# A change to a kernel

A Trainium2 kernel in raw Bass for eight cores. Each change is traced through the code before it is run; then its result is given, and at the end why.

## The inputs

From the reference program:

~~~python
kernel_name = 'mk_prb_d1_jaxref_1024_c130fe'
def setup_inputs(seed: int = 0):
    np.random.seed(seed)
    _w = jnp.asarray
    def _L0_attn_setup():
        import jax, jax.numpy as jnp
        import numpy as np
        import math
        DIM = 1024
        THETA = 10000.0
        def rope_cos_sin(seq_len, dim, dtype=jnp.float32):
            inv = 1.0 / THETA ** (jnp.arange(0, dim, 2, dtype=jnp.float32) / dim)
            t = jnp.arange(seq_len, dtype=jnp.float32)
            ang = jnp.outer(t, inv)
            return (jnp.cos(ang).astype(dtype), jnp.sin(ang).astype(dtype))
        def apply_rotary(x, cos, sin):
            B, S, D = x.shape
            xr = x[..., 0::2]
            xi = x[..., 1::2]
            or_ = xr * cos - xi * sin
            oi_ = xr * sin + xi * cos
            return jnp.stack([or_, oi_], axis=-1).reshape(B, S, D)
        key = jax.random.key(seed)
        ks = jax.random.split(key, 5)
        B, S, D = (4, 2048, DIM)
        x = jax.random.normal(ks[0], (B, S, D), dtype=jnp.float32)
        s = 1.0 / math.sqrt(D)
        wq = jax.random.normal(ks[1], (D, D), dtype=jnp.float32) * s
        wk = jax.random.normal(ks[2], (D, D), dtype=jnp.float32) * s
        wv = jax.random.normal(ks[3], (D, D), dtype=jnp.float32) * s
        wo = jax.random.normal(ks[4], (D, D), dtype=jnp.float32) * s
        return {'x': x, 'wq': wq, 'wk': wk, 'wv': wv, 'wo': wo}
    _L0_attn_in = _L0_attn_setup()
    def _L0_ffn_setup():
        import jax, jax.numpy as jnp
        import numpy as np
        HIDDEN = 1024
        N_ROUTED = 16
        N_SHARED = 2
        TOP_K = 2
        MID_R = HIDDEN // 4
        MID_S = HIDDEN // 2
        key = jax.random.key(seed)
        ks = jax.random.split(key, 8)
        s = 0.02
        return {'x': jax.random.normal(ks[0], (2, 1024, HIDDEN), dtype=jnp.float32), 'router_w': jax.random.normal(ks[1], (HIDDEN, N_ROUTED), dtype=jnp.float32) * s, 'wg_r': jax.random.normal(ks[2], (N_ROUTED, HIDDEN, MID_R), dtype=jnp.float32) * s, 'wu_r': jax.random.normal(ks[3], (N_ROUTED, HIDDEN, MID_R), dtype=jnp.float32) * s, 'wd_r': jax.random.normal(ks[4], (N_ROUTED, MID_R, HIDDEN), dtype=jnp.float32) * s, 'wg_s': jax.random.normal(ks[5], (N_SHARED, HIDDEN, MID_S), dtype=jnp.float32) * s, 'wu_s': jax.random.normal(ks[6], (N_SHARED, HIDDEN, MID_S), dtype=jnp.float32) * s, 'wd_s': jax.random.normal(ks[7], (N_SHARED, MID_S, HIDDEN), dtype=jnp.float32) * s}
    _L0_ffn_in = _L0_ffn_setup()
    _d = {
        "L0_attn_x": _L0_attn_in["x"],
        "L0_attn_wq": _L0_attn_in["wq"],
        "L0_attn_wk": _L0_attn_in["wk"],
        "L0_attn_wv": _L0_attn_in["wv"],
        "L0_attn_wo": _L0_attn_in["wo"],
        "L0_ffn_router_w": _L0_ffn_in["router_w"],
        "L0_ffn_wg_r": _L0_ffn_in["wg_r"],
        "L0_ffn_wu_r": _L0_ffn_in["wu_r"],
        "L0_ffn_wd_r": _L0_ffn_in["wd_r"],
        "L0_ffn_wg_s": _L0_ffn_in["wg_s"],
        "L0_ffn_wu_s": _L0_ffn_in["wu_s"],
        "L0_ffn_wd_s": _L0_ffn_in["wd_s"],
    }
    _x0 = _d["L0_attn_x"]
    _d["L0_attn_x"] = jax.random.normal(jax.random.fold_in(jax.random.key(seed), 1), (8, 4096, 1024), dtype=_x0.dtype)
    del _x0
    return _d
~~~

## The kernel

This version passes the check below. Parts that the changes do not touch are left out, as marked.

~~~python
import math
from contextlib import ExitStack
import numpy as np
import ml_dtypes
import concourse.bass as bass
import concourse.mybir as mybir
from concourse.bass_utils import run_bass_kernel_spmd
F32 = mybir.dt.float32
BF16 = mybir.dt.bfloat16
I32 = mybir.dt.int32
AF = mybir.ActivationFunctionType
ALU = mybir.AluOpType
AX = mybir.AxisListType
BFNP = ml_dtypes.bfloat16
S = 4096
D = 1024
NCH = 8
NE = 16
MID_R = 256
NTT = S // 512
NTOK = S // 128
NRT = 2 * S // 128 + NE - 1
SCALE = 1.0 / 32.0
EPS_LN = 1e-5
EPS_RT = 1e-9
C_ZERO, C_NHALF, C_DESC, C_ROW, C_K, C_T, C_TOK, C_P = 0, 1, 2, 18, 34, 66, 145, 177
NCST = 178
XV, REG, KEEP, END = 16512, 90240, 223360, 229344
class Chain:
    def __init__(self, eng, sem):
        self.eng, self.sem, self.n = eng, sem, 0
    def step(self, inst):
        inst.then_inc(self.sem, 1)
        self.n += 1
    def hold(self):
        self.eng.wait_ge(self.sem, self.n)
def first_plan():
    p = [("N", 0), ("N", 1), ("T", 0), ("N", 2), ("T", 1), ("N", 3), ("T", 2), ("N", 4), ("T", 3),
# ... lines 39 to 47 left out
    for tt in range(2, NTT):
        for m in range(NCH):
            g = 4 * (tt + 1) + m // 2
            if m % 2 == 1 and g + 1 < 4 * min(tt + 2 + m // 7, NTT):
                p.append(("N", g + 1))
            p.append(("GU", tt, m))
            if tt < NTT - 1 and m % 2 == 0:
                p.append(("T", g))
            if tt in (4, 5):
                p.append(("F", 8 * (tt - 4) + m))
            if tt == NTT - 1 and m < 6:
                p.append(("RT", m))
            if m % 2 == 1:
                p.append(("DN", tt - 1, m // 2))
            if tt < NTT - 1 and m % 2 == 1:
                p.append(("R", g))
    p += [("DN", NTT - 1, 0), ("RT", 6), ("DN", NTT - 1, 1), ("RT", 7), ("DN", NTT - 1, 2), ("DN", NTT - 1, 3)]
    return p
def build():
    nc = bass.Bass("TRN2", target_bir_lowering=False)
    root = ExitStack()
    def din(name, shape, dt):
        return nc.dram_tensor(name, shape, dt, kind="ExternalInput").ap()
    def dscr(name, shape, dt):
        return nc.dram_tensor(name, shape, dt).ap()
    x_d = din("x", [S, D], F32)
    wq_d = din("wq", [128, NCH * D], F32)
    wk_d = din("wk", [128, NCH * D], F32)
# ... lines 76 to 87 left out
    out_d = nc.dram_tensor("out", [S + 128, D], F32, kind="ExternalOutput").ap()
    xn_d = dscr("xn_rows", [S + 128, D], BF16)
    q_d = dscr("q_rows", [NTOK, 128, NCH * 128], BF16)
    slot_d = dscr("slots", [128 * NRT, 2], I32)
    def sem(stack, name):
        return stack.enter_context(nc.semaphore(name))
    def sems(stack, name, n):
        return [sem(stack, "%s%d" % (name, i)) for i in range(n)]
    slab = root.enter_context(nc.sbuf_tensor("slab", [128, END - XV], mybir.dt.uint8))
    class Area:
        def __init__(self, at, end):
            self.at, self.end = at, end
        def take(self, name, cols, dt):
            size = -(-cols * (2 if dt == BF16 else 4) // 32) * 32
            t = nc.alloc_sbuf_tensor_at(name, [128, cols], dt, offset=self.at)
            self.at += size
            assert self.at <= self.end, (name, self.at, self.end)
            return t
    keep = Area(KEEP, END)
    sqr = keep.take("squaresS", 3 * 128, BF16)
    ident, ltri, ones = sqr[:, 0:128], sqr[:, 128:256], sqr[:, 256:384]
    rw = keep.take("rwS", NCH * NE, BF16)
    cst = keep.take("cstS", NCST, F32)
# ... lines 111 to 114 left out
    lg_at = keep.at
    lg = keep.take("lgS", NTOK * NE, F32)
    small = keep.take("smallS", 64, F32)
    nc.const_aps.register(F32, 0.0, cst[:, C_ZERO:C_ZERO + 1])
    xv = nc.alloc_sbuf_tensor_at("xvS", [128, 9 * 4096], BF16, offset=XV)
    pall = root.enter_context(nc.psum_tensor("pall", [128, 4096], F32))
    def bank(b):
        return pall[:, b * 512:(b + 1) * 512]
    def bank16(b):
        return bank(b).bitcast(BF16)
    def xnt(tt, c):
        o = (tt + 1) * 4096 + c * 512
        return xv[:, o:o + 512]
    def run_block(tensor, vector, scalar, sync, gpsimd):
        with nc.Block() as block:
            block.tensor(tensor)
            block.vector(vector)
            block.scalar(scalar)
            block.sync(sync)
            block.gpsimd(gpsimd)
    wa_at, wb_at, wvo_at = REG + 65536, REG + 81920, REG + 98304
    stage_at, base_at = REG + 114688, REG + 126976
    def sb_at(name, cols, dt, at):
        return nc.alloc_sbuf_tensor_at(name, [128, cols], dt, offset=at)
# ... lines 139 to 141 left out
    def phase_s():
# ... lines 143 to 148 left out
        wo = sb_at("s_wo", NCH * D, BF16, wb_at)
        xs = [sb_at("s_x%d" % i, D, F32, (wvo_at if i < 4 else wb_at) + 4096 * (i % 4))
              for i in range(8)]
        xs += [sb_at("s_x%d" % (8 + i), D, F32, stage_at + 4096 * i) for i in range(3)]
        xr = [sb_at("s_xr%d" % i, D, BF16, wa_at + 2048 * i) for i in range(8)]
        xr += [sb_at("s_xr%d" % (8 + i), D, BF16, XV + 2048 * i) for i in range(2)]
        th = [sb_at("s_th%d" % i, 512, F32, XV + 4096 + 2048 * i) for i in range(2)]
        dst = [sb_at("s_dst%d" % i, 512, F32, base_at + 2048 * i) for i in range(3)]
        def xb(g):
            return g if g < 8 else 8 + g % 3
        def xrb(g):
            return g if g < 8 else 8 + g % 2
# ... lines 161 to 170 left out
        e16 = [rs.take("s_e%d" % i, 16, F32) for i in range(4)]
        s_c, s_c2 = sem(st, "s_cst"), sem(st, "s_rww")
        s_x, s_xst = sems(st, "s_xl", 11), sems(st, "s_xst", 10)
        s_w = sems(st, "s_wgu", NCH)
        s_wd, s_wv, s_wo, s_kq = sem(st, "s_wdl"), sem(st, "s_wvl"), sem(st, "s_wol"), sem(st, "s_kql")
        s_stat, s_pow, s_norm = sem(st, "s_stat"), sem(st, "s_pow"), sem(st, "s_norm")
        s_tp, s_tev = sem(st, "s_turn"), sem(st, "s_tev")
        s_b1, s_b1e = sem(st, "s_b1"), sem(st, "s_b1e")
        s_g, s_u, s_th, s_h = sem(st, "s_gate"), sem(st, "s_up"), sem(st, "s_tanh"), sem(st, "s_h")
        s_dn, s_dne, s_st = sem(st, "s_dn"), sem(st, "s_dne"), sems(st, "s_store", 3)
        s_own, s_pown = sem(st, "s_own"), sem(st, "s_pown")
        s_abf, s_rank, s_lm, s_ex = sem(st, "s_abf"), sem(st, "s_rank"), sem(st, "s_lm"), sem(st, "s_ex")
        s_pads, s_fill, s_zero = sem(st, "s_pads"), sem(st, "s_fill"), sem(st, "s_zero")
        plan = first_plan()
        gu_no = {p[1:]: i for i, p in enumerate([p for p in plan if p[0] == "GU"])}
        b1_no = {p: i for i, p in enumerate([p for p in plan if p[0] in "RF"])}
        NB1 = len(b1_no)
        def tensor(pe):
            pe.wait_ge(s_c, 32)
            for p in plan:
                if p[0] == "T":
# ... lines 192 to 196 left out
                    for c in range(NCH):
                        mm = pe.matmul(bank16(b)[:, c * 128:c * 128 + 128],
                                       xr[xrb(g)][:, c * 128:c * 128 + 128], ident,
                                       start=True, stop=True, is_transpose=True)
                    mm.then_inc(s_tp, 1)
                elif p[0] == "R":
# ... lines 203 to 226 left out
                elif p[0] == "GU":
# ... lines 228 to 234 left out
                    if q >= 2:
                        pe.wait_ge(s_h, q - 1)
                    for c in range(NCH):
                        mm = pe.matmul(bank(b), wg[:, m * 1024 + c * 128:m * 1024 + c * 128 + 128],
# ... lines 239 to 244 left out
                elif p[0] == "DN":
                    tt, j = p[1:]
                    if tt == 0 and j == 0:
                        pe.wait_ge(s_wd, 16 * NCH)
                    pe.wait_ge(s_h, gu_no[tt, 7] + 1)
                    for h in range(2):
                        d = 8 * tt + 2 * j + h
# ... lines 252 to 258 left out
                        mm.then_inc(s_dn, 1)
                elif p[0] == "RT" and p[1] == 3:
                    pe.wait_ge(s_abf, 1)
                    pe.wait_ge(s_b1e, NB1)
                    pe.matmul(bank(0), ltri, abf[:, :], start=True, stop=False)
                    for t in range(NTOK - 1):
                        n = NTOK - 1 - t
                        src = abf[:, t * NE:(t + 1) * NE].rearrange("p (o e) -> p o e", o=1)
                        pe.matmul(bank(0)[:, (t + 1) * NE:NTOK * NE].rearrange("p (t e) -> p t e", e=NE),
                                  ones, src.to_broadcast([128, n, NE]),
                                  start=False, stop=(t == NTOK - 2))
                    for t in range(NTOK):
                        mm = pe.matmul(bank(1)[:, 0:NE], ones, abf[:, t * NE:(t + 1) * NE],
                                       start=(t == 0), stop=(t == NTOK - 1))
                    mm.then_inc(s_rank, 1)
        def scalar(act):
            act.wait_ge(s_c, 32)
            act.activation(small[:, 60:61], cst[:, C_ZERO:C_ZERO + 1], AF.Tanh)
            for p in plan:
# ... lines 278 to 286 left out
                elif p[0] == "T":
# ... lines 288 to 290 left out
                    act.wait_ge(s_tp, g + 1)
                    act.copy(xv[:, o:o + 4096].rearrange("p (c t) -> p c t", c=NCH)[
                        :, :, (g % 4) * 128:(g % 4) * 128 + 128],
                        bank16(b).rearrange("p (c t) -> p c t", c=NCH)).then_inc(s_tev, 1)
                elif p[0] == "GU":
                    q = gu_no[p[1:]]
                    act.wait_ge(s_g, q + 1)
                    if q >= 2:
                        act.wait_ge(s_h, q - 1)
                    act.activation(th[q % 2][:, :], bank(2 + 2 * (q % 2)), AF.Tanh, scale=0.5
                                   ).then_inc(s_th, 1)
                elif p[0] == "DN":
                    for h in range(2):
                        d = 8 * p[1] + 2 * p[2] + h
                        act.wait_ge(s_dn, d + 1)
                        if d >= 3:
                            act.wait_ge(s_st[d % 3], 16 * (d // 3))
                        act.copy(dst[d % 3][:, :], bank(6 + h)).then_inc(s_dne, 1)
                elif p[0] == "RT" and p[1] == 3:
                    act.wait_ge(s_lm, 1)
                    act.activation(t1[:, :], t1[:, :], AF.Exp)
                    act.activation(v32[3][:, :], v32[3][:, :], AF.Exp).then_inc(s_ex, 1)
        def vector(dve):
            own = Chain(dve, s_own)
            def do(inst):
                own.step(inst)
                own.hold()
            def over_t(v):
                return v.rearrange("p (t o) -> p t o", o=1).to_broadcast([128, NTOK, NE])
            def over_e(v):
                return v.rearrange("p (o e) -> p o e", o=1).to_broadcast([128, NTOK, NE])
            def te(a):
                return a[:, :].rearrange("p (t e) -> p t e", e=NE)
            desc = cst[:, C_DESC:C_DESC + NE]
            tok1 = cst[:, C_TOK:C_TOK + NTOK]
            def best(src, one, m):
                do(dve.reduce_max(m, te(src), AX.X))
                do(dve.tensor_tensor(te(t1), te(src), over_t(m), ALU.is_ge))
                do(dve.tensor_tensor(te(t1), te(t1), over_e(desc), ALU.mult))
                do(dve.reduce_max(v32[2][:, :], te(t1), AX.X))
                do(dve.tensor_tensor(te(one), te(t1), over_t(v32[2][:, :]), ALU.is_equal))
            def route(k):
                own.hold()
                if k == 0:
                    dve.wait_ge(s_norm, NTOK)
                    dve.wait_ge(s_tp, NTOK)
                    dve.wait_ge(s_xst[8], 16 * 12)
                    dve.wait_ge(s_xst[9], 16 * 12)
# ... lines 339 to 409 left out
            for p in plan:
                if p[0] == "N":
                    g = p[1]
                    s, xx = stat[g % 3], xs[xb(g)]
                    dve.wait_ge(s_x[xb(g)], 16 * (1 if g < 8 else (g - 8) // 3 + 1))
                    if g >= 3:
                        dve.wait_ge(s_norm, g - 2)
# ... lines 417 to 433 left out
                elif p[0] == "GU":
                    tt, m = p[1:]
                    q = gu_no[p[1:]]
                    b = 2 + 2 * (q % 2)
                    dve.wait_ge(s_th, q + 1)
                    own.step(dve.scalar_tensor_tensor(th[q % 2][:, :], th[q % 2][:, :], 1.0, bank(b),
                                                      ALU.add, ALU.mult))
                    if tt >= 2 and m == 0:
                        dve.wait_ge(s_dn, 8 * (tt - 1))
                    dve.wait_ge(s_u, q + 1)
                    own.hold()
                    dve.scalar_tensor_tensor(hs[tt % 2][:, m * 512:m * 512 + 512], th[q % 2][:, :], 0.5,
                                             bank(b + 1), ALU.mult, ALU.mult).then_inc(s_h, 1)
                elif p[0] == "RT":
                    if p[1] == 0:
                        dve.wait_ge(s_b1e, NB1)
                    route(p[1])
        def gpsimd(gp):
            pn = 0
            def shared(m):
                gp.dma_start(wg[:, m * 1024:(m + 1) * 1024], wgs_d[m]).then_inc(s_w[m], 16)
                gp.dma_start(wu[:, m * 1024:(m + 1) * 1024], wus_d[m]).then_inc(s_w[m], 16)
            shared(0)
            gp.dma_start(rw[:, :], rw_d).then_inc(s_c2, 16)
            for p in plan:
# ... lines 459 to 471 left out
                elif p[0] == "GU":
                    tt, m = p[1:]
                    q = gu_no[p[1:]]
                    if tt == 0 and m + 4 < NCH:
                        if q:
                            gp.wait_ge(s_g, q)
                        shared(m + 4)
                    elif tt == 1 and m < 4:
                        gp.wait_ge(s_g, q)
                        for k in range(2 * m, 2 * m + 2):
# ... lines 482 to 502 left out
            gp.wait_ge(s_fill, 16)
        def sync(sp):
            def load(g):
                sp.dma_start(xs[xb(g)][:, :], x_d[g * 128:g * 128 + 128, :]).then_inc(s_x[xb(g)], 16)
            load(0)
            sp.dma_start(cst[:, :], cst_d).then_inc(s_c, 16)
            sp.dma_start(sqr[:, :], sq_d).then_inc(s_c, 16)
            for g in range(1, 8):
                load(g)
            for p in plan:
                if p[0] == "N":
                    g = p[1]
                    sp.wait_ge(s_norm, g + 1)
                    if 8 <= g + 3 < NTOK:
                        load(g + 3)
                    sp.dma_start(xn_d[g * 128:g * 128 + 128, :], xr[xrb(g)][:, :]
                                 ).then_inc(s_xst[xrb(g)], 16)
                elif p[0] == "DN":
                    tt, j = p[1:]
                    for h in range(2):
                        d = 8 * tt + 2 * j + h
                        sp.wait_ge(s_dne, d + 1)
                        r = tt * 512 + j * 128
                        sp.dma_start(out_d[r:r + 128, h * 512:h * 512 + 512], dst[d % 3][:, :]
                                     ).then_inc(s_st[d % 3], 16)
            for i in range(8):
                sp.wait_ge(s_xst[i], 16)
            for i in range(2):
                sp.wait_ge(s_xst[8 + i], 16 * 12)
            for i in range(3):
                sp.wait_ge(s_st[i], 16 * len([d for d in range(8 * NTT) if d % 3 == i]))
        run_block(tensor, vector, scalar, sync, gpsimd)
        st.close()
    kall = sb_at("kallS", NTT * 4096, BF16, REG)
    q_first = sb_at("q_first", NCH * 128, BF16, lg_at)
    s_q = sems(root, "ql", 2)
    def phase_p():
        st = ExitStack()
        tab = [sb_at("p_tab%d" % i, 1536, F32, stage_at + 6144 * i) for i in range(2)]
        rot = sb_at("p_rot", 1024, F32, base_at)
        qst = sb_at("p_qst", 1024, BF16, base_at + 4096)
        s_tab, s_qst = sems(st, "p_tab", 2), sem(st, "p_qst")
        s_pair, s_rope, s_v, s_ve = sem(st, "p_pair"), sem(st, "p_rope"), sem(st, "p_v"), sem(st, "p_ve")
        s_own, s_slot, s_back = sem(st, "p_own"), sem(st, "p_slot"), sem(st, "p_back")
        NI = NTT * 4
        pairs = ((0, 1), (2, 3), (6, 7))
# ... lines 549 to 570 left out
        def scalar(act):
            for i in range(NI):
                for h in range(2):
                    act.wait_ge(s_v, 2 * i + h + 1)
                    act.copy(xv[:, i * 1024 + h * 512:i * 1024 + h * 512 + 512], bank(4 + h)
                             ).then_inc(s_ve, 1)
        def vector(dve):
# ... lines 578 to 602 left out
        def gpsimd(gp):
            for n in range(64):
                gp.wait_ge(s_pair, 3 * n // 4 + 1)
                gp.indirect_dma_start(slot_d, bass.IndirectOffsetOnAxis(ap=sidx[:, n:n + 1], axis=0),
                                      rec[:, 2 * n:2 * n + 2], None).then_inc(s_slot, 16)
            gp.wait_ge(s_slot, 16 * 64)
            gp.dma_start(tabl[:, :], slot_d.rearrange("(p t) c -> p (t c)", t=NRT)).then_inc(s_back, 16)
            gp.wait_ge(s_back, 16)
        def sync(sp):
            def table(i):
                sp.dma_start(tab[i % 2][:, :], tab_d[i]).then_inc(s_tab[i % 2], 16)
            table(0)
            table(1)
            for i in range(NI):
                tt, c = i // 4, i % 4
                sp.wait_ge(s_rope, 2 * i + 2)
                if i + 2 < NI:
                    table(i + 2)
                for half in range(2):
                    col = (c + 4 * half) * 128
                    sp.dma_start(q_d[4 * tt:4 * tt + 4, :, col:col + 128].rearrange("t p q -> p t q"),
                                 qst[:, half * 512:half * 512 + 512].rearrange("p (t q) -> p t q", t=4)
                                 ).then_inc(s_qst, 16)
                if i == 3:
                    sp.wait_ge(s_qst, 32 * 4)
                    sp.dma_start(q_first[:, :], q_d[0]).then_inc(s_q[0], 16)
            sp.wait_ge(s_q[0], 16)
            sp.wait_ge(s_qst, 32 * NI)
        run_block(tensor, vector, scalar, sync, gpsimd)
        st.close()
    def phase_a():
        ar = Area(REG + 65536, KEEP)
        sc = ar.take("a_sc", S, F32)
        pr = ar.take("a_pr", S, BF16)
        qb = [q_first, ar.take("a_q1", NCH * 128, BF16)]
        ob = ar.take("a_o", D, F32)
        wgu = [ar.take("a_wgu%d" % i, 2 * NCH * MID_R, BF16) for i in range(2)]
        wdb = [ar.take("a_wd%d" % i, 2 * D, BF16) for i in range(2)]
        xg = [ar.take("a_xg%d" % i, D, BF16) for i in range(2)]
        xgt = ar.take("a_xgt", D, BF16)
        ta = ar.take("a_t", MID_R, F32)
        hh = ar.take("a_h", MID_R, BF16)
        ht = ar.take("a_ht", MID_R, BF16)
        ys = Area(XV + 8 * 8192, REG)
        yb = [ys.take("a_y%d" % i, D, F32) for i in range(2)]
        pt = [ar.take("a_pt%d" % i, 512, BF16) for i in range(3)]
        mx = small[:, 0:8]
        nmx = [small[:, 8 + i:9 + i] for i in range(2)]
        lp = [small[:, 12 + 4 * i:16 + 4 * i] for i in range(2)]
        rl = [small[:, 20 + i:21 + i] for i in range(2)]
        s_x, s_acc = sem(root, "a_xl"), sem(root, "a_acc")
        s_xg, s_wg, s_wd = sems(root, "a_xgl", 2), sems(root, "a_wgl", 2), sems(root, "a_wdl", 2)
        s_qk, s_se, s_mx, s_exp = sem(root, "a_qk"), sem(root, "a_se"), sem(root, "a_mx"), sem(root, "a_exp")
        s_t, s_te, s_av, s_oe, s_rl = sem(root, "a_t_"), sem(root, "a_te"), sem(root, "a_av"), sem(root, "a_oe"), sem(root, "a_rl")
        s_r1, s_r1e, s_r2, s_th, s_h = sem(root, "a_r1"), sem(root, "a_r1e"), sem(root, "a_r2"), sem(root, "a_th"), sem(root, "a_h_")
        s_r3, s_r3e, s_y, s_ye = sem(root, "a_r3"), sem(root, "a_r3e"), sem(root, "a_y_"), sem(root, "a_ye")
        s_own = sem(root, "a_own")
        B0 = 6
        NSTEP = 8 * NTOK + 9
        def stage(n):
            return ((n - B0) // 3, (n - B0) % 3) if n >= B0 else (-1, 0)
        def tensor(pe):
            def weigh(k):
                pe.wait_ge(s_te, k + 1)
                if k % 8 == 0 and k >= 8:
                    pe.wait_ge(s_oe, k // 8)
                for kc in range(4):
                    for h in range(2):
                        o = (4 * (k % 8) + kc) * 1024 + h * 512
                        mm = pe.matmul(bank(4 + h), pt[k % 3][:, kc * 128:kc * 128 + 128],
                                       xv[:, o:o + 512],
                                       start=(k % 8 == 0 and kc == 0), stop=(k % 8 == 7 and kc == 3))
                mm.then_inc(s_av, 1)
            def turn(k):
                pe.wait_ge(s_exp, 4 * (k // 8) + (k % 8) // 2 + 1)
                if k >= 2:
                    pe.wait_ge(s_te, k - 1)
                for kc in range(4):
                    o = (k % 8) * 512 + kc * 128
                    mm = pe.matmul(bank16(2 + k % 2)[:, kc * 128:kc * 128 + 128], pr[:, o:o + 128],
                                   ident, start=True, stop=True, is_transpose=True)
                mm.then_inc(s_t, 1)
            for n in range(NSTEP):
                i, s = n // 8, n % 8
                if i < NTOK:
                    if s == 0:
                        pe.wait_ge(s_q[i % 2], 16 * (i // 2 + 1))
                    if n >= 2:
                        pe.wait_ge(s_se, n - 1)
                    for c in range(NCH):
                        o = s * 4096 + c * 512
                        mm = pe.matmul(bank(n % 2), qb[i % 2][:, c * 128:c * 128 + 128],
                                       kall[:, o:o + 512], start=(c == 0), stop=(c == NCH - 1))
                    mm.then_inc(s_qk, 1)
                if n >= 9 and n < 8 * NTOK:
                    weigh(n - 9)
                if 8 <= n < 8 * NTOK + 8:
                    turn(n - 8)
                if n >= 8 * NTOK:
                    weigh(n - 9)
                t, what = stage(n)
                if what == 0 and 0 <= t <= NRT:
                    if t >= 1:
                        pe.wait_ge(s_r3e, t)
                        pe.wait_ge(s_wd[(t - 1) % 2], 16 * ((t - 1) // 2 + 1))
                        for m in range(2):
                            mm = pe.matmul(bank(7), ht[:, m * 128:m * 128 + 128],
                                           wdb[(t - 1) % 2][:, m * D:m * D + 512],
                                           start=(m == 0), stop=(m == 1))
                        mm.then_inc(s_y, 1)
                    if t < NRT:
                        pe.wait_ge(s_xg[t % 2], 16 * (t // 2 + 1))
                        for c in range(NCH):
                            mm = pe.matmul(bank16(6)[:, c * 128:c * 128 + 128],
                                           xg[t % 2][:, c * 128:c * 128 + 128], ident,
                                           start=True, stop=True, is_transpose=True)
                        mm.then_inc(s_r1, 1)
                elif what == 1 and 0 <= t <= NRT:
                    if t < NRT:
                        pe.wait_ge(s_wg[t % 2], 16 * (t // 2 + 1))
                        pe.wait_ge(s_r1e, t + 1)
                        if t >= 1:
                            pe.wait_ge(s_ye, 2 * t - 1)
                        for c in range(NCH):
                            mm = pe.matmul(bank(7), xgt[:, c * 128:c * 128 + 128],
                                           wgu[t % 2][:, c * 512:(c + 1) * 512],
                                           start=(c == 0), stop=(c == NCH - 1))
                        mm.then_inc(s_r2, 1)
                    if t >= 1:
                        if t < NRT:
                            pe.wait_ge(s_r1e, t + 1)
                        for m in range(2):
                            mm = pe.matmul(bank(6), ht[:, m * 128:m * 128 + 128],
                                           wdb[(t - 1) % 2][:, m * D + 512:m * D + 1024],
                                           start=(m == 0), stop=(m == 1))
                        mm.then_inc(s_y, 1)
                elif what == 2 and 0 <= t < NRT:
                    pe.wait_ge(s_h, t + 1)
                    if t >= 1:
                        pe.wait_ge(s_ye, 2 * t)
                    for m in range(2):
                        mm = pe.matmul(bank16(6)[:, m * 128:m * 128 + 128], hh[:, m * 128:m * 128 + 128],
                                       ident, start=True, stop=True, is_transpose=True)
                    mm.then_inc(s_r3, 1)
        def scalar(act):
            def expo(i, k):
                if k == 0:
                    act.wait_ge(s_mx, i + 1)
                    if i >= 2:
                        act.wait_ge(s_rl, i - 1)
                if i >= 1:
                    act.wait_ge(s_t, 8 * (i - 1) + 2 * k + 2)
                act.activation(pr[:, k * 1024:(k + 1) * 1024], sc[:, k * 1024:(k + 1) * 1024], AF.Exp,
                               bias=nmx[i % 2], accum_out=lp[i % 2][:, k:k + 1]).then_inc(s_exp, 1)
            for n in range(NSTEP):
                i, s = n // 8, n % 8
                t, what = stage(n)
                if s == 0 and 1 <= i <= NTOK:
                    expo(i - 1, 2)
                if s == 1 and 1 <= i <= NTOK:
                    expo(i - 1, 3)
                if what == 0 and 0 <= t <= NRT:
                    if t >= 1:
                        act.wait_ge(s_y, 2 * t - 1)
                        if t >= 3:
                            act.wait_ge(s_acc, 16 * y_done(t - 3))
                        act.copy(yb[(t - 1) % 2][:, 0:512], bank(7)).then_inc(s_ye, 1)
                    if t < NRT:
                        act.wait_ge(s_r1, t + 1)
                        if t >= 1:
                            act.wait_ge(s_r2, t)
                        act.copy(xgt[:, :], bank16(6)).then_inc(s_r1e, 1)
                elif what == 1 and 0 <= t <= NRT:
                    if t < NRT:
                        act.wait_ge(s_r2, t + 1)
                        if t >= 1:
                            act.wait_ge(s_h, t)
                        act.activation(ta[:, :], bank(7)[:, 0:MID_R], AF.Tanh, scale=0.5).then_inc(s_th, 1)
                    if t >= 1:
                        act.wait_ge(s_y, 2 * t)
                        act.copy(yb[(t - 1) % 2][:, 512:1024], bank(6)).then_inc(s_ye, 1)
                if s == 7 and i < NTOK:
                    expo(i, 0)
                    expo(i, 1)
        def vector(dve):
            own = Chain(dve, s_own)
            w_of = tabl[:, :].rearrange("p (t c) -> p t c", c=2)
            for n in range(NSTEP):
                i, s = n // 8, n % 8
                t, what = stage(n)
                if i < NTOK:
                    dve.wait_ge(s_qk, n + 1)
                    if i >= 1:
                        dve.wait_ge(s_exp, 4 * (i - 1) + s // 2 + 1)
                    dve.tensor_scalar(sc[:, s * 512:(s + 1) * 512], bank(n % 2), SCALE, None,
                                      ALU.mult, ALU.max, accum_out=mx[:, s:s + 1]).then_inc(s_se, 1)
                    if s == 7:
                        dve.wait_ge(s_se, n + 1)
                        if i >= 2:
                            dve.wait_ge(s_exp, 4 * (i - 1))
                        dve.reduce_max(nmx[i % 2], mx, AX.X, negate=True).then_inc(s_mx, 1)
                if s == 4 and 1 <= i <= NTOK:
                    dve.wait_ge(s_exp, 4 * i)
                    if i >= 3:
                        dve.wait_ge(s_oe, i - 2)
                    own.step(dve.reduce_sum(rl[(i - 1) % 2], lp[(i - 1) % 2], AX.X))
                    own.hold()
                    dve.reciprocal(rl[(i - 1) % 2], rl[(i - 1) % 2]).then_inc(s_rl, 1)
                if s == 0 and i >= 2:
                    a = i - 2
                    dve.wait_ge(s_av, 8 * a + 8)
                    dve.wait_ge(s_x, 16 * (a + 1))
                    dve.wait_ge(s_rl, a + 1)
                    dve.scalar_tensor_tensor(ob[:, :], pall[:, 4 * 512:6 * 512], rl[a % 2], ob[:, :],
                                             ALU.mult, ALU.add).then_inc(s_oe, 1)
                k = n - 8
                if 0 <= k < 8 * NTOK:
                    dve.wait_ge(s_t, k + 1)
                    if k >= 3:
                        dve.wait_ge(s_av, k - 2)
                    dve.tensor_copy(pt[k % 3][:, :], bank16(2 + k % 2)[:, 0:512]).then_inc(s_te, 1)
                if what == 1 and 0 <= t < NRT:
                    dve.wait_ge(s_th, t + 1)
                    own.step(dve.scalar_tensor_tensor(ta[:, :], ta[:, :], 1.0, bank(7)[:, 0:MID_R],
                                                      ALU.add, ALU.mult))
                    if t >= 1:
                        dve.wait_ge(s_r3, t)
                    own.hold()
                    dve.scalar_tensor_tensor(hh[:, :], ta[:, :], w_of[:, t, 1:2].bitcast(F32),
                                             bank(7)[:, MID_R:2 * MID_R], ALU.mult, ALU.mult
                                             ).then_inc(s_h, 1)
                elif what == 2 and 0 <= t < NRT:
                    dve.wait_ge(s_r3, t + 1)
                    if t >= 1:
                        dve.wait_ge(s_y, 2 * t)
                    dve.tensor_copy(ht[:, :], bank16(6)[:, 0:MID_R]).then_inc(s_r3e, 1)
        added = []
        for n in range(NSTEP):
            t, what = stage(n)
            if n % 8 == 0 and n >= 16:
                added.append(("O", n // 8 - 2))
            if what == 1 and 1 <= t <= NRT:
                added.append(("Y", t - 1))
        def y_done(t):
            return added.index(("Y", t)) + 1
        def o_done(i):
            return added.index(("O", i)) + 1
        def gpsimd(gp):
            row_of = tabl[:, :].rearrange("p (t c) -> p t c", c=2)
            def rows(t):
                gp.indirect_dma_start(xg[t % 2][:, :], None, xn_d,
                                      bass.IndirectOffsetOnAxis(ap=row_of[:, t, 0:1], axis=0)
                                      ).then_inc(s_xg[t % 2], 16)
            def gate_up(t):
                gp.indirect_dma_start(wgu[t % 2][:, :], None, wgu_d,
                                      bass.IndirectOffsetOnAxis(ap=widx[:, t:t + 1], axis=0),
                                      bounds_check=last_row, oob_is_err=False).then_inc(s_wg[t % 2], 16)
            def down(t):
                gp.indirect_dma_start(wdb[t % 2][:, :], None, wdr_d,
                                      bass.IndirectOffsetOnAxis(ap=widx[:, t:t + 1], axis=0),
                                      bounds_check=last_row, oob_is_err=False).then_inc(s_wd[t % 2], 16)
            last_row = gp.to_reg(NE * 128 - 1)
            rows(0)
            gate_up(0)
            rows(1)
            down(0)
            gate_up(1)
            for n in range(NSTEP):
                t, what = stage(n)
                if n % 8 == 0 and n >= 16:
                    i = n // 8 - 2
                    gp.wait_ge(s_oe, i + 1)
                    if o_done(i) > 1:
                        gp.wait_ge(s_acc, 16 * (o_done(i) - 1))
                    gp.dma_start(out_d[i * 128:i * 128 + 128, :], ob[:, :], accum_op=ALU.add
                                 ).then_inc(s_acc, 16)
                if what == 0 and 0 <= t and t + 2 < NRT:
                    gp.wait_ge(s_r1, t + 1)
                    rows(t + 2)
                if what == 1 and 0 <= t <= NRT:
                    if t + 2 < NRT:
                        gp.wait_ge(s_r2, t + 1)
                        gate_up(t + 2)
                    if t >= 1:
                        gp.wait_ge(s_ye, 2 * t)
                        if y_done(t - 1) > 1:
                            gp.wait_ge(s_acc, 16 * (y_done(t - 1) - 1))
                        gp.indirect_dma_start(
                            out_d, bass.IndirectOffsetOnAxis(ap=row_of[:, t - 1, 0:1], axis=0),
                            yb[(t - 1) % 2][:, :], None, compute_op=ALU.add).then_inc(s_acc, 16)
                    if t + 1 < NRT:
                        if t >= 1:
                            gp.wait_ge(s_y, 2 * t)
                        down(t + 1)
            gp.wait_ge(s_acc, 16 * len(added))
        def sync(sp):
            sp.dma_start(qb[1][:, :], q_d[1]).then_inc(s_q[1], 16)
            sp.dma_start(ob[:, :], x_d[0:128, :]).then_inc(s_x, 16)
            for i in range(NTOK):
                if i + 2 < NTOK:
                    sp.wait_ge(s_qk, 8 * (i + 1))
                    sp.dma_start(qb[i % 2][:, :], q_d[i + 2]).then_inc(s_q[i % 2], 16)
                if i >= 1:
                    sp.wait_ge(s_acc, 16 * o_done(i - 1))
                    sp.dma_start(ob[:, :], x_d[i * 128:i * 128 + 128, :]).then_inc(s_x, 16)
        run_block(tensor, vector, scalar, sync, gpsimd)
    phase_s()
    phase_p()
    phase_a()
    root.close()
    return nc
def chunk_major(w):
    C = w.shape[0] // 128
    return np.ascontiguousarray(
        w.reshape(C, 128, w.shape[1]).transpose(1, 0, 2).reshape(128, -1))
def prep_weights(wq, wk, wv, wo, rw, wgr, wur, wdr, wgs, wus, wds):
    f = np.float32
    order = np.concatenate([np.arange(0, D, 2), np.arange(1, D, 2)])
    wgr, wur, wdr = (np.asarray(a, f) for a in (wgr, wur, wdr))
    gu = np.concatenate([wgr.reshape(NE, NCH, 128, MID_R), wur.reshape(NE, NCH, 128, MID_R)], axis=3)
    wgs, wus, wds = (np.asarray(a, f) for a in (wgs, wus, wds))
    def pieces(w):
        a = w.reshape(2, NCH, 128, 4, 128).transpose(0, 3, 2, 1, 4)
        return np.ascontiguousarray(a.reshape(NCH, 128, NCH * 128))
    return {
        "wq": chunk_major(np.ascontiguousarray(np.asarray(wq, f)[order].T)),
        "wk": chunk_major(np.ascontiguousarray(np.asarray(wk, f)[order].T)),
        "wv": chunk_major(np.asarray(wv, f)),
        "wo": chunk_major(np.ascontiguousarray(np.asarray(wo, f).T)),
        "rw": chunk_major(np.asarray(rw, f)),
        "wgu": np.ascontiguousarray(gu.transpose(0, 2, 1, 3).reshape(NE * 128, 2 * NCH * MID_R)),
        "wdr": np.ascontiguousarray(
            wdr.reshape(NE, 2, 128, D).transpose(0, 2, 1, 3).reshape(NE * 128, 2 * D)),
        "wgs": pieces(wgs),
# ... lines 937 to 939 left out
def host_constants():
# ... lines 941 to 951 left out
    cst[:, C_T:C_T + NRT] = np.arange(NRT)
    cst[:, C_TOK:C_TOK + NTOK] = np.arange(NTOK) * 128 + np.arange(128)[:, None] + 1
    cst[:, C_P] = np.arange(128)
    return {"cst": cst, "zeros": np.zeros((128, D), np.float32), "squares": squares.astype(BFNP), "tab": np.ascontiguousarray(tab)}
_NC_CACHE = {}
def get_nc():
    if "nc" not in _NC_CACHE:
        _NC_CACHE["nc"] = build()
    return _NC_CACHE["nc"]
# ... lines 961 to 979 left out
~~~

## The check

Each version is built for the chip and then run in the instruction-level simulator with its race detector on. The run must end, and the outputs must be finite and agree with the reference within bounds. A version can fail by a data race, a semaphore race, a deadlock, NaN or inf, wrong values, a read of memory that it has not written, or a refusal by the build. The simulator fills memory that was never written with NaN and refuses most reads of bytes that still belong to an earlier tile.

## Change 1, to the kernel above

~~~diff
--- before.py
+++ after.py
@@ -639,13 +639,13 @@
         wgu = [ar.take("a_wgu%d" % i, 2 * NCH * MID_R, BF16) for i in range(2)]
         wdb = [ar.take("a_wd%d" % i, 2 * D, BF16) for i in range(2)]
         xg = [ar.take("a_xg%d" % i, D, BF16) for i in range(2)]
-        xgt = ar.take("a_xgt", D, BF16)
+        xgt = [ar.take("a_xgt%d" % i, D, BF16) for i in range(2)]
         ta = ar.take("a_t", MID_R, F32)
         hh = ar.take("a_h", MID_R, BF16)
         ht = ar.take("a_ht", MID_R, BF16)
         ys = Area(XV + 8 * 8192, REG)
         yb = [ys.take("a_y%d" % i, D, F32) for i in range(2)]
-        pt = [ar.take("a_pt%d" % i, 512, BF16) for i in range(3)]
+        pt = [ar.take("a_pt%d" % i, 512, BF16) for i in range(2)]
         mx = small[:, 0:8]
         nmx = [small[:, 8 + i:9 + i] for i in range(2)]
         lp = [small[:, 12 + 4 * i:16 + 4 * i] for i in range(2)]
@@ -654,7 +654,8 @@
         s_xg, s_wg, s_wd = sems(root, "a_xgl", 2), sems(root, "a_wgl", 2), sems(root, "a_wdl", 2)
         s_qk, s_se, s_mx, s_exp = sem(root, "a_qk"), sem(root, "a_se"), sem(root, "a_mx"), sem(root, "a_exp")
         s_t, s_te, s_av, s_oe, s_rl = sem(root, "a_t_"), sem(root, "a_te"), sem(root, "a_av"), sem(root, "a_oe"), sem(root, "a_rl")
-        s_r1, s_r1e, s_r2, s_th, s_h = sem(root, "a_r1"), sem(root, "a_r1e"), sem(root, "a_r2"), sem(root, "a_th"), sem(root, "a_h_")
+        s_xt = sems(root, "a_xt", 2)
+        s_r2, s_th, s_h = sem(root, "a_r2"), sem(root, "a_th"), sem(root, "a_h_")
         s_r3, s_r3e, s_y, s_ye = sem(root, "a_r3"), sem(root, "a_r3e"), sem(root, "a_y_"), sem(root, "a_ye")
         s_own = sem(root, "a_own")
         B0 = 6
@@ -669,7 +670,7 @@
                 for kc in range(4):
                     for h in range(2):
                         o = (4 * (k % 8) + kc) * 1024 + h * 512
-                        mm = pe.matmul(bank(4 + h), pt[k % 3][:, kc * 128:kc * 128 + 128],
+                        mm = pe.matmul(bank(4 + h), pt[k % 2][:, kc * 128:kc * 128 + 128],
                                        xv[:, o:o + 512],
                                        start=(k % 8 == 0 and kc == 0), stop=(k % 8 == 7 and kc == 3))
                 mm.then_inc(s_av, 1)
@@ -710,27 +711,18 @@
                                            wdb[(t - 1) % 2][:, m * D:m * D + 512],
                                            start=(m == 0), stop=(m == 1))
                         mm.then_inc(s_y, 1)
-                    if t < NRT:
-                        pe.wait_ge(s_xg[t % 2], 16 * (t // 2 + 1))
-                        for c in range(NCH):
-                            mm = pe.matmul(bank16(6)[:, c * 128:c * 128 + 128],
-                                           xg[t % 2][:, c * 128:c * 128 + 128], ident,
-                                           start=True, stop=True, is_transpose=True)
-                        mm.then_inc(s_r1, 1)
                 elif what == 1 and 0 <= t <= NRT:
                     if t < NRT:
                         pe.wait_ge(s_wg[t % 2], 16 * (t // 2 + 1))
-                        pe.wait_ge(s_r1e, t + 1)
+                        pe.wait_ge(s_xt[t % 2], 16 * (t // 2 + 1))
                         if t >= 1:
                             pe.wait_ge(s_ye, 2 * t - 1)
                         for c in range(NCH):
-                            mm = pe.matmul(bank(7), xgt[:, c * 128:c * 128 + 128],
+                            mm = pe.matmul(bank(7), xgt[t % 2][:, c * 128:c * 128 + 128],
                                            wgu[t % 2][:, c * 512:(c + 1) * 512],
                                            start=(c == 0), stop=(c == NCH - 1))
                         mm.then_inc(s_r2, 1)
                     if t >= 1:
-                        if t < NRT:
-                            pe.wait_ge(s_r1e, t + 1)
                         for m in range(2):
                             mm = pe.matmul(bank(6), ht[:, m * 128:m * 128 + 128],
                                            wdb[(t - 1) % 2][:, m * D + 512:m * D + 1024],
@@ -767,11 +759,6 @@
                         if t >= 3:
                             act.wait_ge(s_acc, 16 * y_done(t - 3))
                         act.copy(yb[(t - 1) % 2][:, 0:512], bank(7)).then_inc(s_ye, 1)
-                    if t < NRT:
-                        act.wait_ge(s_r1, t + 1)
-                        if t >= 1:
-                            act.wait_ge(s_r2, t)
-                        act.copy(xgt[:, :], bank16(6)).then_inc(s_r1e, 1)
                 elif what == 1 and 0 <= t <= NRT:
                     if t < NRT:
                         act.wait_ge(s_r2, t + 1)
@@ -818,9 +805,9 @@
                 k = n - 8
                 if 0 <= k < 8 * NTOK:
                     dve.wait_ge(s_t, k + 1)
-                    if k >= 3:
-                        dve.wait_ge(s_av, k - 2)
-                    dve.tensor_copy(pt[k % 3][:, :], bank16(2 + k % 2)[:, 0:512]).then_inc(s_te, 1)
+                    if k >= 2:
+                        dve.wait_ge(s_av, k - 1)
+                    dve.tensor_copy(pt[k % 2][:, :], bank16(2 + k % 2)[:, 0:512]).then_inc(s_te, 1)
                 if what == 1 and 0 <= t < NRT:
                     dve.wait_ge(s_th, t + 1)
                     own.step(dve.scalar_tensor_tensor(ta[:, :], ta[:, :], 1.0, bank(7)[:, 0:MID_R],
@@ -877,7 +864,7 @@
                     gp.dma_start(out_d[i * 128:i * 128 + 128, :], ob[:, :], accum_op=ALU.add
                                  ).then_inc(s_acc, 16)
                 if what == 0 and 0 <= t and t + 2 < NRT:
-                    gp.wait_ge(s_r1, t + 1)
+                    gp.wait_ge(s_xt[t % 2], 16 * (t // 2 + 1))
                     rows(t + 2)
                 if what == 1 and 0 <= t <= NRT:
                     if t + 2 < NRT:
@@ -896,15 +883,27 @@
                         down(t + 1)
             gp.wait_ge(s_acc, 16 * len(added))
         def sync(sp):
+            def turned(t):
+                sp.wait_ge(s_xg[t % 2], 16 * (t // 2 + 1))
+                if t >= 2:
+                    sp.wait_ge(s_r2, t - 1)
+                sp.dma_start_transpose(xgt[t % 2][:, :].rearrange("p (c r) -> p c r", c=NCH), xg[t % 2][:, :]
+                                       ).then_inc(s_xt[t % 2], 16)
             sp.dma_start(qb[1][:, :], q_d[1]).then_inc(s_q[1], 16)
             sp.dma_start(ob[:, :], x_d[0:128, :]).then_inc(s_x, 16)
-            for i in range(NTOK):
-                if i + 2 < NTOK:
+            for t in range(2):
+                turned(t)
+            for n in range(NSTEP):
+                i = n // 8
+                t, what = stage(n)
+                if n % 8 == 7 and i + 2 < NTOK:
                     sp.wait_ge(s_qk, 8 * (i + 1))
                     sp.dma_start(qb[i % 2][:, :], q_d[i + 2]).then_inc(s_q[i % 2], 16)
-                if i >= 1:
-                    sp.wait_ge(s_acc, 16 * o_done(i - 1))
-                    sp.dma_start(ob[:, :], x_d[i * 128:i * 128 + 128, :]).then_inc(s_x, 16)
+                if n % 8 == 1 and 2 <= i <= NTOK:
+                    sp.wait_ge(s_acc, 16 * o_done(i - 2))
+                    sp.dma_start(ob[:, :], x_d[(i - 1) * 128:i * 128, :]).then_inc(s_x, 16)
+                if what == 1 and 0 <= t and t + 2 < NRT:
+                    turned(t + 2)
         run_block(tensor, vector, scalar, sync, gpsimd)
     phase_s()
     phase_p()
~~~

### Trace

1. Hunks in order.
 - Allocation: `xgt` goes from one 2048-byte tile to two; `pt` goes from three 1024-byte tiles to two.
 - Semaphores: `s_r1` and `s_r1e` go; `s_xt` (two) arrives.
 - `weigh`: `pt[k % 2]`.
 - PE stage 0: loses the eight transposes into bank 6. PE stage 1: waits `s_xt[t % 2]`, reads `xgt[t % 2]`, drops both `s_r1e` waits.
 - ACT stage 0: loses the copy from bank 6 to `xgt`.
 - DVE: `pt[k % 2]`, with the wait `s_av >= k - 1` from k = 2.
 - gpsimd: `rows(t + 2)` waits `s_xt` in place of `s_r1`.
 - sync: new `turned(t)`, a DMA transpose from `xg` to `xgt`; the loop now runs over n instead of i.

2. Space, in bytes. `ar` runs from REG+65536 = 155776 to KEEP = 223360, which is 67584.
 - `sc` 16384, `pr` 8192, `a_q1` 2048 and `ob` 4096 make 30720.
 - `wgu` 16384, `wdb` 8192 and `xg` 4096 bring 59392.
 - `xgt` 4096 gives 63488; `ta` 1024, `hh` 512 and `ht` 512 give 65536.
 - `pt` 2 x 1024 gives 67584.
 The assertion is `self.at <= self.end`, so an exact fit is accepted. `yb` fills `ys` exactly (82048 to 90240) and is unchanged.

3. Is the new DMA legal? It is issued from SP, the dtype is bf16, the source has 128 partitions and the destination is SBUF. The Trainium skill's DMA page asks for HWDGE, 2-byte elements, a partition count that is a multiple of 16, 32-byte alignment and an SBUF destination. REG = 90240 = 32 x 2820 and all sizes before `xgt` are multiples of 32, so alignment holds. The destination view "p (c r) -> p c r" keeps partitions in dim 0, and c and r stay inside a row.

4. Is the layout right? The removed code put the transpose of `xg[:, c*128:+128]` at columns c*128, that is, xgt[p, c*128+r] = xg[r, c*128+p]. A transpose of [128, 1024] has 1024 rows of 128; row c*128+p lands at out[p, c, :] if the builder cuts rows into blocks of 128 partitions. The matmul reads `xgt[t % 2][:, c*128:c*128+128]` as lhsT with hidden index c*128+p, matching weights stored with the chunk outermost. The builder's handling of a 3-D output is not printed. The shape [128, 8, 128] has the same 131072 elements and is the natural reading, but this leaves some risk.

5. Could two transposing streams overlap? Only SP transposes; the gpsimd gathers of `xg`, `wgu` and `wdb` are plain indirect copies. The page's corruption hazard needs two streams, and there is one. Transposes t = 0 and 1 can both be in flight, from the same stream.

6. `xg` hand-over. `rows(0)` and `rows(1)` are issued on gpsimd without a data wait. `turned(0)` waits `s_xg[0] >= 16`, and `turned(1)` waits `s_xg[1] >= 16`. At n = 6 gpsimd waits `s_xt[0] >= 16` and issues `rows(2)` into `xg[0]`, after the transpose has read it. For t = 40, `turned(40)` waits `s_xg[0] >= 336`; `rows(42)` then waits `s_xt[0] >= 336`. At the end, `rows(78)` is issued at t = 76. Each increment on one of these semaphores is waited for before the next on it is issued, so no count can be met by another DMA.

7. `xgt` hand-over. `turned(2)` overwrites `xgt[0]`, read by matmul group 0. It waits `s_r2 >= 1`, which group 0 gives by completing. In general `s_r2 >= t - 1` means groups 0..t-2 are done. The reader waits `s_xt[t % 2] >= 16 * (t // 2 + 1)`. Last: `turned(78)` at t = 76 waits `s_r2 >= 77`, then PE at t = 78 waits `s_xt[0] >= 640`; `s_xt[0]` has 40 transposes by then.

8. Do the removed `s_r1e` waits expose bank 6? Its remaining writers are the second half of y (stage 1) and the `hh` transposes (stage 2). Stage 1 at t writes after the DVE read of the previous `hh` transposes; PE waited `s_r3e >= t` at stage 0 of t. Stage 2 writes after the ACT copy of y: `pe.wait_ge(s_ye, 2 * t)`. The t = 79 tail uses the same `s_r3e >= 79`. Both readers are covered without `s_r1e`.

9. Bank 7 after the ACT removal. y's first half at t follows DVE's read of bank 7, since PE waited `s_h >= t` at stage 2 of t-1. The gate/up matmuls wait `s_ye >= 2t - 1`, the ACT copy. ACT's removed `s_r2 >= t` wait guarded only `xgt`; its tanh still waits `s_r2 >= t + 1`.

10. `pt` with two slots. The DVE copy k overwrites slot k % 2, read by `weigh(k-2)`; `s_av >= k - 1` is exactly that group finished. k = 2 waits for 1, k = 255 waits for 254. PE read `weigh(k)` waits `s_te >= k + 1`. Can the tighter wait lock up? At step n DVE wants `weigh(n-10)`, which PE issues at step n-1, needing `s_te >= n - 9`, a DVE copy of step n-2. For n >= 256, where `turn` comes before `weigh`, `weigh(n-10)` is still in PE step n-1. No cycle.

11. SP order, with its blocking waits. Before the loop: the q and x loads, then `turned(0)` and `turned(1)`, which need only gpsimd's opening gathers. n = 7: waits `s_qk >= 8` (PE step 7), loads q 2, then `turned(2)` needs `rows(2)` (gpsimd n = 6) and `s_r2 >= 1` (PE n = 7, which needs `s_xt[0]`, already issued). In the middle, PE at n = 7 + 3t needs `turned(t)`, issued at SP step n-6. gpsimd at stage 0 of t, n = 6 + 3t, needs it too, from SP step n-5. SP at n = 8i+1 waits for O(i-2), added by gpsimd at step 8i, after DVE step 8i and `weigh` in PE step 8i. These look back to SP steps before 8i+1, so the chain closes.

12. Are the x loads intact? The condition `2 <= i <= NTOK` gives rows block i-1 = 1..31; the last is n = 257, below NSTEP = 265. `ob` block a+1 is loaded after O(a) completes, and DVE at step 8(a+3) waits `s_x >= 16 * (a + 2)`. `n % 8 == 7` with i + 2 < 32 gives q loads 2..31, each after the eight score groups of block i have read the slot. Same counts as before.

13. Moved addresses versus the earlier phases: the waits at the end of the printed sync and gpsimd programs of phase_p finish their DMAs; its PE, ACT and DVE work is separated by the Block end. Parts of phase_p are left out and are not judged. The new tiles are written before they are read: `xg` by the gathers, `xgt` by `turned`, `pt` by DVE.

14. Weighing: no unordered pair, no ambiguous count and no cycle was found, and space fits to the byte. The riskiest new access is the SP transpose writing `xgt[t % 2]`; it is closed by `sp.wait_ge(s_r2, t - 1)` before it and `pe.wait_ge(s_xt[t % 2], 16 * (t // 2 + 1))` after it. What remains is the builder's treatment of the 3-D transposed output, which would show as a refusal or wrong values. The forecast is a pass.

Verdict before the run: it passes the check (chance of passing: 82 in 100).

### Result

The version passed the check. It also gave the right result on a Trainium2 chip.

## Why change 1 passed

A near version deadlocked:

~~~text
DeadlockException: Deadlock detected!
simulate(): machine quiescent with 5 timeline(s) still parked — deadlock:
  Core 0: DVE is stuck at I-17794 (EventSemaphore, just before kernel.py:803): a_xl (Sem172) is 496 and must be >= 512. Everything found on this core that adds to it has run; SP I-19100 (DMACopy, kernel.py:904) is the last in program order.
  Core 0: PL is stuck at I-20060 (EventSemaphore, just before kernel.py:864): a_oe (Sem187) is 31 and must be >= 32. DVE I-17796 (TensorScalarPtr, kernel.py:803) would add 1, but comes 2 instructions after I-17794, where DVE is stuck.
[cut]
~~~

From that version to this one:

~~~diff
--- before.py
+++ after.py
@@ -900,7 +900,7 @@
                     sp.wait_ge(s_qk, 8 * (i + 1))
                     sp.dma_start(qb[i % 2][:, :], q_d[i + 2]).then_inc(s_q[i % 2], 16)
-                if n % 8 == 1 and 3 <= i < NTOK + 2:
-                    sp.wait_ge(s_acc, 16 * o_done(i - 3))
-                    sp.dma_start(ob[:, :], x_d[(i - 2) * 128:(i - 1) * 128, :]).then_inc(s_x, 16)
+                if n % 8 == 1 and 2 <= i <= NTOK:
+                    sp.wait_ge(s_acc, 16 * o_done(i - 2))
+                    sp.dma_start(ob[:, :], x_d[(i - 1) * 128:i * 128, :]).then_inc(s_x, 16)
                 if what == 1 and 0 <= t and t + 2 < NRT:
                     turned(t + 2)
~~~

The easiest place to break was the rebuilt SP loop. It issues the residual loads into `ob` while DVE counts them on `s_x`, which the message calls `a_xl`.

DVE adds block a at n = 8(a + 2), after `dve.wait_ge(s_x, 16 * (a + 1))`. For a = 31 that is n = 264 and a count of 512, so 32 loads are needed. One comes before the loop. `if n % 8 == 1 and 2 <= i <= NTOK:` gives i = 2..32, blocks 1..31, the last at n = 257. Each follows `sp.wait_ge(s_acc, 16 * o_done(i - 2))`, which is O(i - 2) at n = 8i, so `ob` is free.

The near version's `3 <= i < NTOK + 2` wanted i = 33, or n = 265, but NSTEP is 265 and n ends at 264. The loop loaded only blocks 1..30, which with block 0 before it makes 31 loads in all. That matches `a_xl` at 496 where 512 is needed, with SP's I-19100 last in program order. DVE parks at I-17794. I-17796, two instructions later, never raises `a_oe` from 31 to 32, so the Pool queue waits at I-20060.

The deciding rule comes from the code: where nothing else adds to the semaphore, a loop, together with what is issued before it, must issue every increment that its last waiter counts.

The trace in hindsight. The forecast was right. Step 12 decided it: it counted blocks 1..31, placed the last load at n = 257 below NSTEP = 265, and matched it to DVE's `16 * (a + 2)` for block a + 1. Step 11 gives the accompanying order.

The space sum of 67584 bytes, the `s_xt` count of 640 and the `pt` wait of 254 all recount. Step 4 rested on a guess about how the builder lays out the 3-D transposed output, and step 13 left the unprinted phase_p lines unjudged. The simulator pass settles both for the checker, and the right result on the chip agrees for that run.

To carry over. When a per-block loop is flattened into a per-step loop, find the last step at which each load's condition holds within the loop bound, and compare the total increments, the pre-loop load included, with the last consumer's wait.
